# A change to a kernel

A Trainium2 kernel in raw Bass. Each change is traced through the code before it is run; then its result is given, and at the end why.

## The inputs

From the reference program:

~~~python
kernel_name = 'mk_macaron_d1_jaxref_r8_aea259'
_drawn_inputs = setup_inputs
def setup_inputs(seed: int=0):
    np.random.seed(seed)
    _w = jnp.asarray
    def _L0_attn_setup():
        import jax, jax.numpy as jnp
        import numpy as np
        NUM_HEADS = 16
        key = jax.random.key(seed)
        ks = jax.random.split(key, 11)
        B, S, D = (4, 128, 128)
        M = 128
        hd = D // NUM_HEADS
        s = 0.02
        return {'x': jax.random.normal(ks[0], (B, S, D), jnp.float32), 'Wq': jax.random.normal(ks[1], (D, D), jnp.float32) * s, 'bq': jax.random.normal(ks[2], (D,), jnp.float32) * s, 'Wk': jax.random.normal(ks[3], (D, D), jnp.float32) * s, 'bk': jax.random.normal(ks[4], (D,), jnp.float32) * s, 'Wv': jax.random.normal(ks[5], (D, D), jnp.float32) * s, 'bv': jax.random.normal(ks[6], (D,), jnp.float32) * s, 'Wo': jax.random.normal(ks[7], (D, D), jnp.float32) * s, 'bo': jax.random.normal(ks[8], (D,), jnp.float32) * s, 'rel_k': jax.random.normal(ks[9], (2 * M + 1, hd), jnp.float32), 'rel_v': jax.random.normal(ks[10], (2 * M + 1, hd), jnp.float32)}
    _L0_attn_in = _L0_attn_setup()
    def _L0_ffn_setup():
        import jax, jax.numpy as jnp
        import numpy as np
        HIDDEN = 128
        INTER = 512
        key = jax.random.key(seed)
        k1, k2, k3, k4, k5 = jax.random.split(key, 5)
        hidden_states = jax.random.normal(k1, (4, 256, HIDDEN), dtype=jnp.float32)
        W1 = jax.random.normal(k2, (HIDDEN, INTER), dtype=jnp.float32) * (1.0 / np.sqrt(HIDDEN))
        b1 = jax.random.normal(k3, (INTER,), dtype=jnp.float32) * 0.02
        W2 = jax.random.normal(k4, (INTER, HIDDEN), dtype=jnp.float32) * (1.0 / np.sqrt(INTER))
        b2 = jax.random.normal(k5, (HIDDEN,), dtype=jnp.float32) * 0.02
        return {'hidden_states': hidden_states, 'W1': W1, 'b1': b1, 'W2': W2, 'b2': b2}
    _L0_ffn_in = _L0_ffn_setup()
    _d = {'L0_attn_x': _L0_attn_in['x'], 'L0_attn_Wq': _L0_attn_in['Wq'], 'L0_attn_bq': _L0_attn_in['bq'], 'L0_attn_Wk': _L0_attn_in['Wk'], 'L0_attn_bk': _L0_attn_in['bk'], 'L0_attn_Wv': _L0_attn_in['Wv'], 'L0_attn_bv': _L0_attn_in['bv'], 'L0_attn_Wo': _L0_attn_in['Wo'], 'L0_attn_bo': _L0_attn_in['bo'], 'L0_attn_rel_k': _L0_attn_in['rel_k'], 'L0_attn_rel_v': _L0_attn_in['rel_v'], 'L0_ffn_W1': _L0_ffn_in['W1'], 'L0_ffn_b1': _L0_ffn_in['b1'], 'L0_ffn_W2': _L0_ffn_in['W2'], 'L0_ffn_b2': _L0_ffn_in['b2']}
    _x0 = _d['L0_attn_x']
    _d['L0_attn_x'] = jax.random.normal(jax.random.fold_in(jax.random.key(seed), 1), (8, 512, 128), dtype=_x0.dtype)
    del _x0
    return _d
def setup_inputs(seed=0):
    import zlib
    import numpy as np
    out = dict(_drawn_inputs(seed))
    spreads = {}
    factors = {'L0_attn_Wq': 6.465,
     'L0_attn_bq': 8.0,
     'L0_attn_Wk': 8.0,
     'L0_attn_bk': 8.0,
     'L0_attn_Wv': 7.096,
     'L0_attn_bv': 8.0,
     'L0_attn_bo': 3.181,
     'L0_attn_rel_k': 5.117,
     'L0_ffn_b1': 5.104,
     'L0_ffn_b2': 3.433}
    for name, (base, spread) in spreads.items():
        noise = np.random.default_rng([zlib.crc32(name.encode()), seed]).standard_normal(out[name].shape)
        drawn = base * np.exp(spread * noise) if base else spread * noise
        out[name] = jnp.asarray(drawn.astype(out[name].dtype))
    for name, factor in factors.items():
        out[name] = (out[name] * factor).astype(out[name].dtype)
    return out
~~~

## The kernel

This version passes the check below. Parts that the changes do not touch are left out, as marked.

~~~python
from contextlib import ExitStack
import numpy as np
import concourse.bass as bass
from concourse import mybir
F32 = mybir.dt.float32
BF16 = mybir.dt.bfloat16
ALU = mybir.AluOpType
ACT = mybir.ActivationFunctionType
AX = mybir.AxisListType
RMAX = bass.bass_isa.ReduceOp.max
P = 128
B, S, D = 8, 512, 128
H, HD = 16, 8
INTER = 512
REL = 128
NC = S // P
UQ = 32
UPG = P // UQ
UPB = S // UQ
COLS = H * UQ
EPS = 1e-5
SCALE = float(HD) ** -0.5
PAIRS = [(0, 0), (0, 1), (0, 2), (1, 0), (1, 1), (1, 2), (2, 0), (2, 1)]
NP = len(PAIRS)
Q_ROWS = [slice(0, 3), slice(3, 6), slice(6, 8)]
K_ROWS = [slice(0, 7, 3), slice(1, 8, 3), slice(2, 6, 3)]
HALF = NP * HD
TR0, TRW = 512, 1024
TV0 = 2 * P - 1
TVW = 3 * P
OCT = 8
NO = P // OCT
SUM_ROW = 3 * HD
def seat(h):
    return (h // 3, h % 3, 0) if h < 12 else (h - 12, 0, 1)
BY_QUADRANT = sorted(range(H), key=lambda h: (seat(h)[2], seat(h)[1], seat(h)[0]))
UP, DOWN = 1, 2
LAST_T = 3 * NC
KEYS, QUERIES, VALUES = LAST_T + 1, LAST_T + 2, LAST_T + 3
NSTAGE = LAST_T + 4
def by_act(k):
    return sum(1 for s in range(k + 1) if s <= LAST_T and s % 3 != DOWN or s in (KEYS, QUERIES))
ACT_STAGES = by_act(NSTAGE - 1)
def stages_at(t):
    if t % 2 == 0 and 2 <= t <= 2 * NC + 2:
        return [(3 * t // 2 - 3,), (3 * t // 2 - 2,), (3 * t // 2 - 1,)]
    return [(), (VALUES,) if t == VALUES_AT else (), ()]
NORMS = NC + 1
VALUES_AT = 2 * NC + 3
K_SLOT = 2 * NC + 3
Q_SLOT = 2 * NC + 3
QEO_SLOT = Q_SLOT + 2
V_RAW_SLOT = VALUES_AT + 1
V_SLOT = 3
TAIL = 10
def constants():
    p = np.arange(P)
    ident = np.eye(P, dtype=np.float32)
    sel = np.zeros((P, 3, 32), np.float32)
    for place in range(3):
        sel[p, place, HD * place + p % HD] = 1
    spread = np.zeros((P, 2, P), np.float32)
    for region in range(2):
        place = (p % 32) // HD if region == 0 else 0 * p
        spread[p - p % 32 + SUM_ROW + np.where(place < 3, place, 0), region, p] = 1
    own = np.zeros((P, 2, OCT), np.float32)
    own[p, p // 64, 7 - (p % 64) // 8] = 1
    part = np.zeros((P, 3), np.float32)
    part[p, [PAIRS[r % NP][1] for r in p]] = 1
    return np.ascontiguousarray(np.concatenate(
        [ident, spread.reshape(P, -1), sel.reshape(P, -1), own.reshape(P, -1), part], axis=1))
CW = constants().shape[1]
ZEROED = 7
def build(nc, x, wqT, wkT, wvT, woT, bq, bk, bv, bo, relkT, relv, w1, b1, w2, b2, cst, out):
    with ExitStack() as ctx:
        def sb(name, shape, dt=F32):
            return ctx.enter_context(nc.sbuf_tensor(name, shape, dt))
        def ps(name, shape):
            return ctx.enter_context(nc.psum_tensor(name, shape, F32))
        def sem(name):
            return ctx.enter_context(nc.semaphore(name))
        stack_k = nc.dram_tensor("stack_k", (2, H, HD, NP, S), BF16).ap()
        stack_q = nc.dram_tensor("stack_q", (2, H, HD, NP, S), BF16).ap()
        stack_qe = nc.dram_tensor("stack_qe", (2, H, HD, NP, S), BF16).ap()
        stack_qo = nc.dram_tensor("stack_qo", (2, H, HD, NP, S), BF16).ap()
        relv_ext = nc.dram_tensor("relv_ext", (2 * TV0 + 1, HD), F32).ap()
        w1_sb = sb("w1_sb", [P, INTER])
        w2_sb = sb("w2_sb", [P, NC, D])
        wq_sb, wk_sb, wv_sb = (sb(n, [P, D]) for n in ("wq_sb", "wk_sb", "wv_sb"))
        wo_sb = sb("wo_sb", [P, 2, D])
        b1_sb = sb("b1_sb", [P, NC])
        bq_sb, bk_sb = sb("bq_sb", [P, 1]), sb("bk_sb", [P, 1])
        bv_sb, bo_sb, b2_sb = sb("bv_sb", [P, D]), sb("bo_sb", [P, D]), sb("b2_sb", [P, D])
        b2_half = sb("b2_half", [P, D])
        relv_far = sb("relv_far", [P, 2, HD])
        cst_sb = sb("cst_sb", [P, CW])
        ident = cst_sb[:, 0:P]
        spread = cst_sb[:, P:3 * P].rearrange("p (a b) -> p a b", a=2)
        sel = cst_sb[:, 3 * P:3 * P + 96].rearrange("p (a b) -> p a b", a=3)
        own = cst_sb[:, 3 * P + 96:3 * P + 96 + 2 * OCT].rearrange("p (a b) -> p a b", a=2)
        part = cst_sb[:, 3 * P + 96 + 2 * OCT:CW]
        tr = sb("tr", [P, TRW], BF16)
        tv = sb("tv", [P, TVW * HD])
        x_in = sb("x_in", [P, NC, D])
# ... lines 105 to 119 left out
        qf, kf = sb("qf", [P, S]), sb("kf", [P, S])
        qp, kp = sb("qp", [P, 3, S], BF16), sb("kp", [P, 3, S], BF16)
# ... lines 122 to 129 left out
        mtmp = sb("mtmp", [P, 2, H, UQ])
        mx = [sb(f"mx{i}", [P, COLS]) for i in range(2)]
        mall = [sb(f"mall{i}", [P, COLS]) for i in range(2)]
        rown = sb("rown", [P, H, P])
        trf = rown[:, 0:TRW // P, :].rearrange("p a b -> p (a b)")
        trr = rown[:, TRW // P:2 * TRW // P, :].rearrange("p a b -> p (a b)")
        trp = mtmp[:, 0].rearrange("p h q -> p (h q)").bitcast(BF16)
        o_sb, rden, attT = (sb(n, [P, 2, P]) for n in ("o_sb", "rden", "attT"))
        ps_s = ps("ps_s", [P, NC * COLS])
        ps_r = ps("ps_r", [P, 512])
        ps_o = ps("ps_o", [P, 512])
        ps_a = ps("ps_a", [P, 512])
        ps_b = ps("ps_b", [P, 512])
        c_loaded = sem("c_loaded")
# ... lines 144 to 155 left out
        q_split, k_split = sem("q_split"), sem("k_split")
# ... lines 157 to 159 left out
        k_stored, q_stored = sem("k_stored"), sem("q_stored")
# ... lines 161 to 166 left out
        shifted = sem("shifted")
        exped = sem("exped")
        v_used = sem("v_used")
        rel_done = sem("rel_done")
        masked = sem("masked")
        o_done = sem("o_done")
        o_copied, spread_done = sem("o_copied"), sem("spread_done")
        wo_zeroed, ones_set = sem("wo_zeroed"), sem("ones_set")
        rden_made, att_made = sem("rden_made"), sem("att_made")
        post_mm = sem("post_mm")
        x2_made = sem("x2_made")
        xn3T_made, h3_made = sem("xn3T_made"), sem("h3_made")
        xf_made, fin_made = sem("xf_made"), sem("fin_made")
# ... lines 180 to 182 left out
        out_t = out.rearrange("b (t p) d -> b t p d", p=P)
        loads = [
            (w1_sb[:], w1), (w2_sb[:], w2.rearrange("(c p) d -> p c d", p=P)),
            (wq_sb[:], wqT), (wk_sb[:], wkT), (wv_sb[:], wvT),
            (b1_sb[:], b1), (bq_sb[:], bq), (bk_sb[:], bk),
            (bv_sb[:], bv), (bo_sb[:], bo), (b2_sb[:], b2), (cst_sb[:], cst),
        ]
        NEARW = 2 * REL + 1
# ... lines 191 to 193 left out
                loads.append((trf[HALF * n + NP * d:HALF * n + NP * (d + 1), j0:j0 + NEARW],
                              relkT[d:d + 1, :].to_broadcast([NP, NEARW])))
        far_rows = [relv[0:1, :], relv[2 * REL:2 * REL + 1, :]]
        N_LOADS = len(loads) + 3 + 8
        block = ctx.enter_context(nc.Block())
        def every_batch(e, body, tail):
            body(0, 0, True)
            with e.Fori(0, (B - 2) // 2) as n:
                body(2 * n + 1, 1, True)
                body(2 * n + 2, 0, True)
            body(B - 1, 1, False)
            tail(B - 1)
        def at_least(e, s, n):
            if not isinstance(n, int) or n > 0:
                e.wait_ge(s, n)
        def stands_alone(e):
            e.sem_inc(wait_held, 1)
        def live(G):
            return not isinstance(G, int) or 0 <= G < B * NC
        @block.sync
        def _(sp):
            sp.dma_start(x_in[:], x_t[0]).then_inc(x_loaded, 16)
            mid = TV0 - REL
            sp.dma_start(relv_ext[mid:mid + NEARW, :], relv).then_inc(ext_made, 16)
            sp.dma_start(relv_ext[0:mid, :], bass.AP(relv.tensor, 0, [[0, mid], [1, HD]])).then_inc(ext_made, 16)
            sp.dma_start(relv_ext[mid + NEARW:, :],
                         bass.AP(relv.tensor, 2 * REL * HD, [[0, mid], [1, HD]])).then_inc(ext_made, 16)
            for dst, src in loads:
                sp.dma_start(dst, src).then_inc(c_loaded, 16)
            sp.wait_ge(wo_zeroed, 1)
            for quad in range(4):
                sp.dma_start(wo_sb[32 * quad:32 * quad + SUM_ROW, 0, :],
                             woT[SUM_ROW * quad:SUM_ROW * (quad + 1), :]).then_inc(c_loaded, 16)
                sp.dma_start(wo_sb[32 * quad:32 * quad + HD, 1, :],
                             woT[4 * SUM_ROW + HD * quad:4 * SUM_ROW + HD * (quad + 1), :]).then_inc(c_loaded, 16)
            for n in range(2):
                sp.dma_start(relv_far[:, n, :],
                             bass.AP(relv.tensor, n * 2 * REL * HD, [[0, P], [1, HD]])).then_inc(c_loaded, 16)
            sp.wait_ge(ext_made, 48)
            sp.dma_start(tv[:], bass.AP(relv_ext.tensor, 0, [[HD, P], [1, TVW * HD]])).then_inc(c_loaded, 16)
            def store_stacks(b, par):
                at_least(sp, k_split, 4 * b + 4)
                for i, pairs in enumerate(K_ROWS):
                    sp.dma_start(stack_k[par].rearrange("h d c s -> (h d) c s")[:, pairs],
                                 kp[:, i:i + 1, :].to_broadcast([P, len(range(NP)[pairs]), S])).then_inc(k_stored, 16)
                at_least(sp, qeo_made, b + 1)
                for i, pairs in enumerate(Q_ROWS):
                    for dst, src in ((stack_q, qp), (stack_qe, qe), (stack_qo, qo)):
                        sp.dma_start(dst[par].rearrange("h d c s -> (h d) c s")[:, pairs],
                                     src[:, i:i + 1, :].to_broadcast([P, len(range(NP)[pairs]), S])
                                     ).then_inc(q_stored, 16)
                sp.wait_ge(k_stored, 48 * (b + 1))
                for hp in range(2):
                    sp.dma_start(k2[par][HALF * hp:HALF * hp + HALF],
                                 stack_k[par].rearrange("(a hp) d c s -> hp (d c) a s", hp=2)[hp]).then_inc(k_ready, 16)
                sp.wait_ge(q_stored, 144 * (b + 1))
            def load_queries(b, par, g):
                at_least(sp, scored, 4 * UPG * (NC * b + g - 1))
                q = slice(P * g, P * g + P)
                for hp in range(2):
                    rows = slice(HALF * hp, HALF * hp + HALF)
                    sp.dma_start(qh[rows, g % 2].rearrange("r (a hp) q -> r hp a q", hp=2)[:, hp],
                                 stack_q[par].rearrange("(a hp) d c s -> hp (d c) a s", hp=2)[hp][:, :, q]
                                 ).then_inc(q_ready[g % 2], 16)
                    sp.dma_start(qq[rows, g % 2],
                                 (stack_qe, stack_qo)[hp][par].rearrange("h d c s -> (d c) h s")[:, :, q]
                                 ).then_inc(q_ready[g % 2], 16)
            def store_out(b, back):
                G = NC * b - back
                if not live(G):
                    return
                at_least(sp, fin_made, G + 1)
                stands_alone(sp)
                bb, g = b - (back + NC - 1) // NC, (-back) % NC
                sp.dma_start(out_t[bb, g], out_sb[g % 2][:]).then_inc(out_stored[g % 2], 16)
# ... lines 269 to 272 left out
            def body(b, par, more):
                if more:
                    at_least(sp, x1_made, 2 * NC * (b + 1))
                    stands_alone(sp)
                    sp.dma_start(x_in[:], x_t[b + 1]).then_inc(x_loaded, 16)
                store_out(b, 3)
                load_queries(b, par, 2)
                store_out(b, 2)
                load_queries(b, par, 3)
                store_out(b, 1)
                if more:
                    store_stacks(b + 1, 1 - par)
                    load_queries(b + 1, 1 - par, 0)
                store_out(b, 0)
                if more:
                    load_queries(b + 1, 1 - par, 1)
            def tail(b):
                for back in (-1, -2, -3):
                    store_out(b, back)
                for i in range(2):
                    sp.wait_ge(out_stored[i], 16 * B * NC // 2)
            every_batch(sp, body, tail)
        @block.tensor
        def _(pe):
            def stage(b, k):
                n = NSTAGE * b + k
                m, part_k = divmod(k, 3)
                if k <= LAST_T and part_k == 0:
                    if m == 0:
                        at_least(pe, v_made, b)
                    else:
                        at_least(pe, xn_made[1], NC * b + m)
                    if m < NC:
                        at_least(pe, xn_made[0], NC * b + m + 1)
                else:
                    at_least(pe, pre_act, ACT_STAGES * b + by_act(k - 1))
                if k == VALUES:
                    for c in range(NC):
                        mm = pe.matmul(ps_a[:, P * c:P * c + P], xn2T[:, P * c:P * c + P], wv_sb[:],
                                       start=True, stop=True)
                elif k > LAST_T:
                    mm = pe.matmul(ps_a[:], (wk_sb if k == KEYS else wq_sb)[:], xn2T[:], start=True, stop=True)
                elif part_k == 0:
                    if m < NC:
                        mm = pe.transpose(ps_a[:, 0:P], xn1[:], ident)
                    if m > 0:
                        mm = pe.transpose(ps_a[:, P:2 * P], xn2[:], ident)
                elif part_k == UP:
                    for i in range(NC):
                        mm = pe.matmul(ps_a[:, P * i:P * i + P], w1_sb[:, P * i:P * i + P], xn1T[:],
                                       start=True, stop=True)
                else:
                    for i in range(NC):
                        mm = pe.matmul(ps_a[:, 0:D], hT[:, i, :], w2_sb[:, i, :], start=(i == 0), stop=(i == NC - 1))
                mm.then_inc(pre_mm, 1)
# ... lines 328 to 354 left out
            def values(b, g, G, half):
                if half == 0:
                    at_least(pe, exped, UPG * (G + 1))
                    at_least(pe, o_copied, G)
                if g == 0:
                    at_least(pe, v_laid, 8 * b + 4 * half + 4)
                for c in range(2 * half, 2 * half + 2):
                    v = v_far if abs(c - g) > 1 else v_pad
                    for n, h in enumerate(BY_QUADRANT):
                        quad, _, region = seat(h)
                        mm = pe.matmul(ps_o[32 * quad:32 * quad + 32, P * region:P * region + P], v[:, c, h, :],
                                       w[g % 2][:, c, h, :], start=(c == 0 and n < 4), stop=False,
                                       skip_group_check=True)
                if half == 1:
                    mm.then_inc(v_used, 1)
            def spread_sums(G):
                at_least(pe, o_copied, G + 1)
                at_least(pe, fin_made, G)
                for region in range(2):
                    mm = pe.matmul(ps_b[:, P * region:P * region + P], spread[:, region, :], o_sb[:, region, :],
                                   start=True, stop=True)
                mm.then_inc(spread_done, 1)
            def relative(g, G, half, ops=range(NO // 4)):
                at_least(pe, masked, 2 * G + half)
                at_least(pe, exped, UPG * G + 2 * (half + 1))
                for op in ops:
                    near = [c for c in range(NC) if abs(c - g) <= 1]
                    for c in near:
                        for jj in range(2):
                            oc = NO // 2 * half + 2 * op + jj
                            i0 = P * (c - g) - OCT * oc + TV0 - (OCT - 1)
                            mm = pe.matmul(ps_r[64 * jj:64 * jj + 64, P * op:P * op + P],
                                           tv[:, HD * i0:HD * (i0 + OCT)],
                                           w[g % 2][:, c, :, OCT * oc:OCT * oc + OCT],
                                           start=(c == near[0]), stop=(c == near[-1]))
                if ops[-1] == NO // 4 - 1:
                    mm.then_inc(rel_done, 1)
            def select(G):
                at_least(pe, masked, 2 * G + 2)
                for h in BY_QUADRANT:
                    quad, place, region = seat(h)
                    mm = pe.matmul(ps_o[32 * quad:32 * quad + 32, P * region:P * region + P], sel[:, place, :],
                                   rown[:, h, :], start=False, stop=(region == 1), skip_group_check=True)
                mm.then_inc(o_done, 1)
            def after(G, k):
                if k == 0:
                    at_least(pe, att_made, G + 1)
                    for region in range(2):
                        mm = pe.matmul(ps_b[:, 0:D], attT[:, region, :], wo_sb[:, region, :],
                                       start=(region == 0), stop=(region == 1))
                elif k == 1:
                    at_least(pe, xn_made[2], G + 1)
                    mm = pe.transpose(ps_b[:, 0:P], xn3[:], ident)
                elif k == 2:
                    at_least(pe, xn3T_made, G + 1)
                    for i in range(NC):
                        mm = pe.matmul(ps_b[:, P * i:P * i + P], w1_sb[:, P * i:P * i + P], xn3T[:],
                                       start=True, stop=True)
                else:
                    at_least(pe, h3_made, G + 1)
                    for i in range(NC):
                        mm = pe.matmul(ps_b[:, 0:D], h3T[:, i, :], w2_sb[:, i, :], start=(i == 0), stop=(i == NC - 1))
                mm.then_inc(post_mm, 1)
            def slot(b, par, t, more):
                g, j = divmod(t, UPG)
                G = NC * b + g
# ... lines 421 to 433 left out
                    if live(G - 2):
                        select(G - 2)
                elif j == 1:
                    if live(G - 2):
                        spread_sums(G - 2)
                    if live(G - 1):
                        relative(vg, G - 1, 0, range(2, NO // 4))
                        values(vb, vg, G - 1, 0)
                elif j == 2:
                    if live(G - 1):
                        values(vb, vg, G - 1, 1)
                    if live(G - 2):
                        after(G - 2, 0)
                else:
                    if live(G - 2):
                        after(G - 2, 1)
                    if live(G - 1):
                        relative(vg, G - 1, 1)
                    if live(G - 2):
                        after(G - 2, 2)
                for k in end:
                    stage(b + 1, k)
            pe.wait_ge(c_loaded, 16 * N_LOADS)
            for k in range(NSTAGE):
                stage(0, k)
            pe.wait_ge(tr_step, 11)
            def body(b, par, more):
                for t in range(UPB):
                    slot(b, par, t, more)
            def tail(b):
                for t in range(UPB, UPB + TAIL):
                    slot(b, 1, t, False)
            every_batch(pe, body, tail)
        @block.scalar
        def _(act):
            def stage(b, k):
                if by_act(k) == by_act(k - 1):
                    return
                at_least(act, pre_mm, NSTAGE * b + k + 1)
                m, part_k = divmod(k, 3)
                if k == KEYS:
                    at_least(act, k_split, 4 * b)
                    ins = act.activation(kf[:], ps_a[:], ACT.Identity, bias=bk_sb[:, 0:1])
                elif k == QUERIES:
                    at_least(act, q_split, 4 * b)
                    ins = act.activation(qf[:], ps_a[:], ACT.Identity, bias=bq_sb[:, 0:1])
                elif part_k == 0:
                    if m < NC:
                        ins = act.copy(xn1T[:], ps_a[:, 0:P])
                    if m > 0:
                        ins = act.copy(xn2T[:, P * (m - 1):P * m], ps_a[:, P:2 * P])
                else:
                    for i in range(NC):
                        ins = act.activation(hT[:, i, :], ps_a[:, P * i:P * i + P], ACT.Relu, bias=b1_sb[:, i:i + 1])
                ins.then_inc(pre_act, 1)
            def evacuate(b, t):
                g, j = divmod(t, UPG)
                u, G = UPB * b + t, NC * b + g
                if j == 0:
                    at_least(act, rel_done, 2 * G - 2)
                for pair in range(2):
                    at_least(act, scored, 4 * u + 2 * pair + 2)
                    dst = w[g % 2][:, 2 * pair:2 * pair + 2, :, UQ * j:UQ * j + UQ].rearrange("p c h q -> p (c h) q")
                    src = ps_s[:, 2 * COLS * pair:2 * COLS * (pair + 1)].rearrange("p (a q) -> p a q", q=UQ)
                    act.copy(dst, src).then_inc(evacuated, 1)
            def exponent(u, t):
                g, j = divmod(t % UPB, UPG)
                at_least(act, shifted, u + 1)
                v = w[g % 2][:, :, :, UQ * j:UQ * j + UQ].rearrange("p c h q -> p (c h) q")
                act.activation(v, v, ACT.Exp, scale=SCALE).then_inc(exped, 1)
            def even_odd(b):
                at_least(act, q_split, 4 * b + 4)
                at_least(act, q_stored, 144 * b)
                for i, dst in enumerate((qe, qo)):
                    ins = act.copy(dst[:].rearrange("p a (s two) -> p a s two", two=2)[:, :, :, i],
                                   qp[:].rearrange("p a (s two) -> p a s two", two=2)[:, :, :, i])
                ins.then_inc(qeo_made, 1)
            def slot(b, t, more):
                g, j = divmod(t, UPG)
                G = NC * b + g
# ... lines 514 to 541 left out
            def body(b, par, more):
                for t in range(UPB):
                    slot(b, t, more)
            def tail(b):
                for t in range(UPB, UPB + TAIL):
                    slot(b, t, False)
            every_batch(act, body, tail)
        @block.vector
        def _(dve):
            def statistics(i, n, src):
                dve.bn_stats(st[:, i, :], src).then_inc(stats[i], 1)
                at_least(dve, stats[i], 2 * n + 1)
                stands_alone(dve)
                dve.bn_aggr(mv[:, i, :], st[:, i, :]).then_inc(stats[i], 1)
            def normalise(i, src, dst):
                dve.tensor_scalar(dst, src, mv[:, i, 0:1], rstd[:, i:i + 1],
                                  ALU.subtract, ALU.mult).then_inc(xn_made[i], 1)
# ... lines 559 to 577 left out
            def norm_apply(b, par, m):
                at_least(dve, rstd_made[0], NORMS * b + m + 1)
                if m > 0:
                    normalise(1, x1[par][:, m - 1, :], xn2[:])
                if m < NC:
                    normalise(0, x_in[:, m, :], xn1[:])
            def stage(b, k):
                if k == QUERIES:
                    at_least(dve, pre_act, ACT_STAGES * b + by_act(k))
                    at_least(dve, q_stored, 144 * b)
                    dve.tensor_copy(qp[:, 0, :], qf[:]).then_inc(q_split, 1)
                    at_least(dve, q_split, 4 * b + 1)
                    dve.tensor_tensor(qf[:], qf[:], qp[:, 0, :], ALU.subtract).then_inc(q_split, 1)
                    at_least(dve, q_split, 4 * b + 2)
                    dve.tensor_copy(qp[:, 1, :], qf[:]).then_inc(q_split, 1)
                    at_least(dve, q_split, 4 * b + 3)
                    dve.tensor_tensor(qp[:, 2, :], qf[:], qp[:, 1, :], ALU.subtract).then_inc(q_split, 1)
                elif k == VALUES:
                    at_least(dve, pre_mm, NSTAGE * b + k + 1)
                    at_least(dve, v_laid, 8 * b)
                    dve.tensor_tensor(v_raw[:], ps_a[:].rearrange("p (c d) -> p c d", c=NC),
                                      bv_sb[:].unsqueeze(1).to_broadcast([P, NC, D]), ALU.add).then_inc(v_made, 1)
            def chunk_max(b, t):
                g, j = divmod(t, UPG)
                u = UPB * b + t
                at_least(dve, evacuated, 2 * u + 2)
                v = w[g % 2][:, :, :, UQ * j:UQ * j + UQ]
                at_least(dve, maxed, u)
                dve.tensor_tensor(mtmp[:].rearrange("p c h q -> p (c h) q"),
                                  v[:, 0:2].rearrange("p c h q -> p (c h) q"),
                                  v[:, 2:4].rearrange("p c h q -> p (c h) q"), ALU.max).then_inc(mtmp_made, 1)
                at_least(dve, mtmp_made, u + 1)
                dve.tensor_tensor(mx[t % 2][:], mtmp[:, 0].rearrange("p h q -> p (h q)"),
                                  mtmp[:, 1].rearrange("p h q -> p (h q)"), ALU.max).then_inc(maxed, 1)
            def shift(u, t):
                g, j = divmod(t % UPB, UPG)
                at_least(dve, max_known, u + 1)
                v = w[g % 2][:, :, :, UQ * j:UQ * j + UQ]
                m = mall[t % 2][:].rearrange("p (h q) -> p h q", h=H).unsqueeze(1).to_broadcast([P, NC, H, UQ])
                dve.tensor_tensor(v, v, m, ALU.subtract).then_inc(shifted, 1)
            def mask(G, half):
                at_least(dve, rel_done, 2 * G + half + 1)
                if half == 0:
                    at_least(dve, o_done, G)
                r = ps_r[:].rearrange("p (o h q) -> p h o q", h=H, q=OCT)
                for jj in range(2):
                    dst = rown[:, :, 64 * half:64 * half + 64].rearrange("p h (o j q) -> p h o j q", j=2, q=OCT)[:, :, :, jj]
                    m = own[:, jj, :].unsqueeze(1).unsqueeze(1).to_broadcast([P, H, 4, OCT])
                    ins = dve.tensor_tensor(dst, r, m, ALU.mult)
                ins.then_inc(masked, 1)
            def attention(G):
                at_least(dve, spread_done, G + 1)
                dve.reciprocal(rden[:].rearrange("p r q -> p (r q)"), ps_b[:, 0:2 * P]).then_inc(rden_made, 1)
                at_least(dve, rden_made, G + 1)
                dve.tensor_tensor(attT[:], o_sb[:], rden[:], ALU.mult).then_inc(att_made, 1)
            def residual(G, g, par):
                at_least(dve, post_mm, 4 * G + 1)
                dve.tensor_tensor(xa[:], ps_b[:, 0:D], bo_sb[:], ALU.add).then_inc(x2_made, 1)
                at_least(dve, x2_made, 2 * G + 1)
                dve.tensor_tensor(x2[g % 2][:], xa[:], x1[par][:, g, :], ALU.add).then_inc(x2_made, 1)
                at_least(dve, x2_made, 2 * G + 2)
                statistics(2, G, x2[g % 2][:])
                at_least(dve, stats[2], 2 * G + 2)
                dve.tensor_scalar(var[:, 2:3], mv[:, 2, 1:2], EPS, None, ALU.add).then_inc(var_made[1], 1)
            def finish(G, g, b_last):
                at_least(dve, post_mm, 4 * G + 4)
                dve.scalar_tensor_tensor(out=xf[:], in0=ps_b[:, 0:D], scalar=0.5, in1=x2[g % 2][:],
                                         op0=ALU.mult, op1=ALU.add).then_inc(xf_made, 1)
                at_least(dve, xf_made, G + 1)
                at_least(dve, out_stored[g % 2], 16 * (2 * b_last + g // 2))
                dve.tensor_tensor(out_sb[g % 2][:], xf[:], b2_half[:], ALU.add).then_inc(fin_made, 1)
            def slot(b, par, t, more):
                g, j = divmod(t, UPG)
                G = NC * b + g
                def back(n):
                    q, place = divmod(g - n, NC)
                    return place, (par + q) % 2, b + q
# ... lines 655 to 679 left out
                    chunk_max(b, t)
                if t <= UPB and not (isinstance(b, int) and UPB * b + t == 0):
                    shift(UPB * b + t - 1, t - 1)
            dve.memset(wo_sb[:], 0.0).then_inc(wo_zeroed, 1)
            dve.memset(qe[:], 0.0).then_inc(zeroed, 1)
            dve.memset(qo[:], 0.0).then_inc(zeroed, 1)
            dve.memset(mv[:], 1.0).then_inc(zeroed, 1)
            dve.wait_ge(c_loaded, 16 * N_LOADS)
            dve.tensor_scalar(b2_half[:], b2_sb[:], 0.5, None, ALU.mult).then_inc(half_made, 1)
            dve.wait_ge(zeroed, ZEROED)
            for m in range(NORMS):
# ... lines 691 to 716 left out
            def body(b, par, more):
                for t in range(UPB):
                    slot(b, par, t, more)
            def tail(b):
                for t in range(UPB, UPB + TAIL):
                    slot(b, 1, t, False)
            every_batch(dve, body, tail)
        @block.gpsimd
        def _(pool):
            def split_keys(b, part):
                if part == 0:
                    at_least(pool, pre_act, ACT_STAGES * b + by_act(KEYS))
                    at_least(pool, k_stored, 48 * b)
                    stands_alone(pool)
                    pool.tensor_copy(kp[:, 0, :], kf[:]).then_inc(k_split, 1)
                    at_least(pool, k_split, 4 * b + 1)
                    pool.tensor_tensor(kf[:], kf[:], kp[:, 0, :], ALU.subtract).then_inc(k_split, 1)
                else:
                    at_least(pool, k_split, 4 * b + 2)
                    stands_alone(pool)
                    pool.tensor_copy(kp[:, 1, :], kf[:]).then_inc(k_split, 1)
                    at_least(pool, k_split, 4 * b + 3)
                    pool.tensor_tensor(kp[:, 2, :], kf[:], kp[:, 1, :], ALU.subtract).then_inc(k_split, 1)
            def sum_values(b, n):
                at_least(pool, v_made, b + 1)
                src = v_raw[:, 2 * n:2 * n + 2, :].rearrange("p c (h d) -> p (c h) d", d=HD)
                dst = v_sum[:, 2 * n:2 * n + 2, :].rearrange("p c (h d) -> p (c h) d", d=HD)
                far = relv_far[:, n, :].unsqueeze(1).to_broadcast([P, 2 * H, HD])
                pool.tensor_tensor(dst, src, far, ALU.add).then_inc(v_sums, 1)
            def lay_values(b, n):
                src, dst = ((v_raw, v_pad), (v_sum, v_far))[n]
                at_least(pool, v_used, NC * b)
                at_least(pool, v_sums, 2 * b + 2)
                stands_alone(pool)
                for place in range(4):
                    lo, hi, step = (place, 12, 3) if place < 3 else (12, H, 1)
                    c0 = HD * (place % 3)
                    pool.tensor_copy(
                        dst[:, :, lo:hi:step, c0:c0 + HD],
                        src[:].rearrange("p c (h d) -> p c h d", d=HD)[:, :, lo:hi:step, :]).then_inc(v_laid, 1)
            def root(i, n):
                cols = (slice(0, 2), slice(2, 3))[i]
                at_least(pool, var_made[i], n + 1)
                pool.tensor_tensor(rstd[:, cols], var[:, cols], minus_half[:, 0:2 - i], ALU.pow).then_inc(rstd_made[i], 1)
            def slot(b, t, more):
                u = UPB * b + t
                g, j = divmod(t, UPG)
                G = NC * b + g
# ... lines 765 to 797 left out
            def body(b, par, more):
                for t in range(UPB):
                    slot(b, t, more)
            def tail(b):
                for t in range(UPB, UPB + TAIL):
                    slot(b, t, False)
            every_batch(pool, body, tail)
def kernel(**inputs):
# ... lines 806 to 808 left out
    def rows(v):
        return np.broadcast_to(v, (P, v.shape[0]))
# ... lines 811 to 821 left out
    args = [nc.dram_tensor(k, v.shape, mybir.dt.from_np(v.dtype), kind="ExternalInput").ap()
            for k, v in arrays.items()]
    out = nc.dram_tensor("out", (B, S, D), F32, kind="ExternalOutput").ap()
# ... lines 825 to 828 left out
~~~

## The check

Each version is built for the chip and then run in the instruction-level simulator with its race detector on. The run must end, and the outputs must be finite and agree with the reference within bounds. A version can fail by a data race, a semaphore race, a deadlock, NaN or inf, wrong values, a read of memory that it has not written, or a refusal by the build. The simulator fills memory that was never written with NaN and refuses most reads of bytes that still belong to an earlier tile. The race detector takes semaphore waits and drains, with what follows from them, as order. Queue order serves between TensorE's matmuls and transposes, except in the row-tile case below; on another engine it does not order a compute instruction's write after an earlier compute instruction's read, whatever the distance. It also counts as data races, when nothing orders them, two engines on one PSUM bank and 32-partition quadrant, reads included; two matmuls from different row tiles of one tiling mode into one bank and quadrant; and two Pool instructions in which different Q7 cores both read or both write the same 16 partitions, the cores being counted from each operand's start partition. A wait on an engine's compute instruction covers its earlier compute instructions. Most reads of SBUF or PSUM bytes last written under another tensor's name are refused, padding included.

## Change 1, to the kernel above

~~~diff
--- before.py
+++ after.py
@@ -49,7 +49,7 @@
 VALUES_AT = 2 * NC + 3
 K_SLOT = 2 * NC + 3
 Q_SLOT = 2 * NC + 3
-QEO_SLOT = Q_SLOT + 2
+QEO_SLOT = Q_SLOT + 1
 V_RAW_SLOT = VALUES_AT + 1
 V_SLOT = 3
 TAIL = 10
@@ -60,15 +60,18 @@
     for place in range(3):
         sel[p, place, HD * place + p % HD] = 1
     spread = np.zeros((P, 2, P), np.float32)
-    for region in range(2):
-        place = (p % 32) // HD if region == 0 else 0 * p
-        spread[p - p % 32 + SUM_ROW + np.where(place < 3, place, 0), region, p] = 1
-    own = np.zeros((P, 2, OCT), np.float32)
-    own[p, p // 64, 7 - (p % 64) // 8] = 1
+    gather = np.zeros((P, 2, P), np.float32)
+    for h in range(H):
+        quad, place, region = seat(h)
+        for d in range(HD):
+            spread[32 * quad + SUM_ROW + place, region, HD * h + d] = 1
+            gather[32 * quad + HD * place + d, region, HD * h + d] = 1
+    own = np.zeros((P, OCT), np.float32)
+    own[p, 7 - (p % 64) // 8] = 1
     part = np.zeros((P, 3), np.float32)
     part[p, [PAIRS[r % NP][1] for r in p]] = 1
     return np.ascontiguousarray(np.concatenate(
-        [ident, spread.reshape(P, -1), sel.reshape(P, -1), own.reshape(P, -1), part], axis=1))
+        [ident, spread.reshape(P, -1), gather.reshape(P, -1), sel.reshape(P, -1), own, part], axis=1))
 CW = constants().shape[1]
 ZEROED = 7
 def build(nc, x, wqT, wkT, wvT, woT, bq, bk, bv, bo, relkT, relv, w1, b1, w2, b2, cst, out):
@@ -86,8 +89,7 @@
         relv_ext = nc.dram_tensor("relv_ext", (2 * TV0 + 1, HD), F32).ap()
         w1_sb = sb("w1_sb", [P, INTER])
         w2_sb = sb("w2_sb", [P, NC, D])
-        wq_sb, wk_sb, wv_sb = (sb(n, [P, D]) for n in ("wq_sb", "wk_sb", "wv_sb"))
-        wo_sb = sb("wo_sb", [P, 2, D])
+        wq_sb, wk_sb, wv_sb, wo_sb = (sb(n, [P, D]) for n in ("wq_sb", "wk_sb", "wv_sb", "wo_sb"))
         b1_sb = sb("b1_sb", [P, NC])
         bq_sb, bk_sb = sb("bq_sb", [P, 1]), sb("bk_sb", [P, 1])
         bv_sb, bo_sb, b2_sb = sb("bv_sb", [P, D]), sb("bo_sb", [P, D]), sb("b2_sb", [P, D])
@@ -96,9 +98,10 @@
         cst_sb = sb("cst_sb", [P, CW])
         ident = cst_sb[:, 0:P]
         spread = cst_sb[:, P:3 * P].rearrange("p (a b) -> p a b", a=2)
-        sel = cst_sb[:, 3 * P:3 * P + 96].rearrange("p (a b) -> p a b", a=3)
-        own = cst_sb[:, 3 * P + 96:3 * P + 96 + 2 * OCT].rearrange("p (a b) -> p a b", a=2)
-        part = cst_sb[:, 3 * P + 96 + 2 * OCT:CW]
+        gather = cst_sb[:, 3 * P:5 * P].rearrange("p (a b) -> p a b", a=2)
+        sel = cst_sb[:, 5 * P:5 * P + 96].rearrange("p (a b) -> p a b", a=3)
+        own = cst_sb[:, 5 * P + 96:5 * P + 96 + OCT]
+        part = cst_sb[:, 5 * P + 96 + OCT:CW]
         tr = sb("tr", [P, TRW], BF16)
         tv = sb("tv", [P, TVW * HD])
         x_in = sb("x_in", [P, NC, D])
@@ -130,11 +133,12 @@
         mtmp = sb("mtmp", [P, 2, H, UQ])
         mx = [sb(f"mx{i}", [P, COLS]) for i in range(2)]
         mall = [sb(f"mall{i}", [P, COLS]) for i in range(2)]
-        rown = sb("rown", [P, H, P])
-        trf = rown[:, 0:TRW // P, :].rearrange("p a b -> p (a b)")
-        trr = rown[:, TRW // P:2 * TRW // P, :].rearrange("p a b -> p (a b)")
-        trp = mtmp[:, 0].rearrange("p h q -> p (h q)").bitcast(BF16)
-        o_sb, rden, attT = (sb(n, [P, 2, P]) for n in ("o_sb", "rden", "attT"))
+        rown = sb("rown", [P, H, NO // 2, OCT])
+        trf = w[1][:, 0, 0:H // 2, :].rearrange("p a b -> p (a b)")
+        trr = w[1][:, 0, H // 2:H, :].rearrange("p a b -> p (a b)")
+        trp = w[1][:, 1, 0:H // 4, :].rearrange("p a b -> p (a b)").bitcast(BF16)
+        o_sb = sb("o_sb", [P, 2, P])
+        rden, attT = sb("rden", [P, P]), sb("attT", [P, P])
         ps_s = ps("ps_s", [P, NC * COLS])
         ps_r = ps("ps_r", [P, 512])
         ps_o = ps("ps_o", [P, 512])
@@ -170,8 +174,8 @@
         rel_done = sem("rel_done")
         masked = sem("masked")
         o_done = sem("o_done")
-        o_copied, spread_done = sem("o_copied"), sem("spread_done")
-        wo_zeroed, ones_set = sem("wo_zeroed"), sem("ones_set")
+        o_copied, compacted = sem("o_copied"), sem("compacted")
+        ones_set = sem("ones_set")
         rden_made, att_made = sem("rden_made"), sem("att_made")
         post_mm = sem("post_mm")
         x2_made = sem("x2_made")
@@ -183,7 +187,7 @@
         out_t = out.rearrange("b (t p) d -> b t p d", p=P)
         loads = [
             (w1_sb[:], w1), (w2_sb[:], w2.rearrange("(c p) d -> p c d", p=P)),
-            (wq_sb[:], wqT), (wk_sb[:], wkT), (wv_sb[:], wvT),
+            (wq_sb[:], wqT), (wk_sb[:], wkT), (wv_sb[:], wvT), (wo_sb[:], woT),
             (b1_sb[:], b1), (bq_sb[:], bq), (bk_sb[:], bk),
             (bv_sb[:], bv), (bo_sb[:], bo), (b2_sb[:], b2), (cst_sb[:], cst),
         ]
@@ -194,7 +198,7 @@
                 loads.append((trf[HALF * n + NP * d:HALF * n + NP * (d + 1), j0:j0 + NEARW],
                               relkT[d:d + 1, :].to_broadcast([NP, NEARW])))
         far_rows = [relv[0:1, :], relv[2 * REL:2 * REL + 1, :]]
-        N_LOADS = len(loads) + 3 + 8
+        N_LOADS = len(loads) + 3
         block = ctx.enter_context(nc.Block())
         def every_batch(e, body, tail):
             body(0, 0, True)
@@ -220,19 +224,13 @@
                          bass.AP(relv.tensor, 2 * REL * HD, [[0, mid], [1, HD]])).then_inc(ext_made, 16)
             for dst, src in loads:
                 sp.dma_start(dst, src).then_inc(c_loaded, 16)
-            sp.wait_ge(wo_zeroed, 1)
-            for quad in range(4):
-                sp.dma_start(wo_sb[32 * quad:32 * quad + SUM_ROW, 0, :],
-                             woT[SUM_ROW * quad:SUM_ROW * (quad + 1), :]).then_inc(c_loaded, 16)
-                sp.dma_start(wo_sb[32 * quad:32 * quad + HD, 1, :],
-                             woT[4 * SUM_ROW + HD * quad:4 * SUM_ROW + HD * (quad + 1), :]).then_inc(c_loaded, 16)
             for n in range(2):
                 sp.dma_start(relv_far[:, n, :],
                              bass.AP(relv.tensor, n * 2 * REL * HD, [[0, P], [1, HD]])).then_inc(c_loaded, 16)
             sp.wait_ge(ext_made, 48)
             sp.dma_start(tv[:], bass.AP(relv_ext.tensor, 0, [[HD, P], [1, TVW * HD]])).then_inc(c_loaded, 16)
             def store_stacks(b, par):
-                at_least(sp, k_split, 4 * b + 4)
+                at_least(sp, k_split, 3 * b + 3)
                 for i, pairs in enumerate(K_ROWS):
                     sp.dma_start(stack_k[par].rearrange("h d c s -> (h d) c s")[:, pairs],
                                  kp[:, i:i + 1, :].to_broadcast([P, len(range(NP)[pairs]), S])).then_inc(k_stored, 16)
@@ -367,13 +365,14 @@
                                        skip_group_check=True)
                 if half == 1:
                     mm.then_inc(v_used, 1)
-            def spread_sums(G):
+            def compact(G):
                 at_least(pe, o_copied, G + 1)
-                at_least(pe, fin_made, G)
-                for region in range(2):
-                    mm = pe.matmul(ps_b[:, P * region:P * region + P], spread[:, region, :], o_sb[:, region, :],
-                                   start=True, stop=True)
-                mm.then_inc(spread_done, 1)
+                at_least(pe, xf_made, G)
+                for n, rows in enumerate((spread, gather)):
+                    for region in range(2):
+                        mm = pe.matmul(ps_b[:, P * n:P * n + P], rows[:, region, :], o_sb[:, region, :],
+                                       start=(region == 0), stop=(region == 1))
+                mm.then_inc(compacted, 1)
             def relative(g, G, half, ops=range(NO // 4)):
                 at_least(pe, masked, 2 * G + half)
                 at_least(pe, exped, UPG * G + 2 * (half + 1))
@@ -391,17 +390,19 @@
                     mm.then_inc(rel_done, 1)
             def select(G):
                 at_least(pe, masked, 2 * G + 2)
-                for h in BY_QUADRANT:
-                    quad, place, region = seat(h)
-                    mm = pe.matmul(ps_o[32 * quad:32 * quad + 32, P * region:P * region + P], sel[:, place, :],
-                                   rown[:, h, :], start=False, stop=(region == 1), skip_group_check=True)
+                for jj in range(2):
+                    rows = slice(64 * jj, 64 * jj + 64)
+                    for h in BY_QUADRANT:
+                        quad, place, region = seat(h)
+                        cols = ps_o[32 * quad:32 * quad + 32, P * region:P * region + P]
+                        mm = pe.matmul(cols.rearrange("r (o j q) -> r j o q", j=2, q=OCT)[:, jj],
+                                       sel[rows, place, :], rown[rows, h], start=False,
+                                       stop=(region == 1), skip_group_check=True)
                 mm.then_inc(o_done, 1)
             def after(G, k):
                 if k == 0:
                     at_least(pe, att_made, G + 1)
-                    for region in range(2):
-                        mm = pe.matmul(ps_b[:, 0:D], attT[:, region, :], wo_sb[:, region, :],
-                                       start=(region == 0), stop=(region == 1))
+                    mm = pe.matmul(ps_b[:, 0:D], attT[:], wo_sb[:], start=True, stop=True)
                 elif k == 1:
                     at_least(pe, xn_made[2], G + 1)
                     mm = pe.transpose(ps_b[:, 0:P], xn3[:], ident)
@@ -434,10 +435,11 @@
                     if live(G - 2):
                         select(G - 2)
                 elif j == 1:
-                    if live(G - 2):
-                        spread_sums(G - 2)
                     if live(G - 1):
                         relative(vg, G - 1, 0, range(2, NO // 4))
+                    if live(G - 2):
+                        compact(G - 2)
+                    if live(G - 1):
                         values(vb, vg, G - 1, 0)
                 elif j == 2:
                     if live(G - 1):
@@ -445,10 +447,12 @@
                     if live(G - 2):
                         after(G - 2, 0)
                 else:
+                    if live(G - 1):
+                        relative(vg, G - 1, 1, range(0, 2))
                     if live(G - 2):
                         after(G - 2, 1)
                     if live(G - 1):
-                        relative(vg, G - 1, 1)
+                        relative(vg, G - 1, 1, range(2, NO // 4))
                     if live(G - 2):
                         after(G - 2, 2)
                 for k in end:
@@ -472,11 +476,15 @@
                 at_least(act, pre_mm, NSTAGE * b + k + 1)
                 m, part_k = divmod(k, 3)
                 if k == KEYS:
-                    at_least(act, k_split, 4 * b)
-                    ins = act.activation(kf[:], ps_a[:], ACT.Identity, bias=bk_sb[:, 0:1])
+                    at_least(act, k_split, 3 * b)
+                    at_least(act, k_stored, 48 * b)
+                    act.activation(kf[:], ps_a[:], ACT.Identity, bias=bk_sb[:, 0:1])
+                    ins = act.activation(kp[:, 0, :], ps_a[:], ACT.Identity, bias=bk_sb[:, 0:1])
                 elif k == QUERIES:
-                    at_least(act, q_split, 4 * b)
-                    ins = act.activation(qf[:], ps_a[:], ACT.Identity, bias=bq_sb[:, 0:1])
+                    at_least(act, q_split, 3 * b)
+                    at_least(act, q_stored, 144 * b)
+                    act.activation(qf[:], ps_a[:], ACT.Identity, bias=bq_sb[:, 0:1])
+                    ins = act.activation(qp[:, 0, :], ps_a[:], ACT.Identity, bias=bq_sb[:, 0:1])
                 elif part_k == 0:
                     if m < NC:
                         ins = act.copy(xn1T[:], ps_a[:, 0:P])
@@ -502,7 +510,7 @@
                 v = w[g % 2][:, :, :, UQ * j:UQ * j + UQ].rearrange("p c h q -> p (c h) q")
                 act.activation(v, v, ACT.Exp, scale=SCALE).then_inc(exped, 1)
             def even_odd(b):
-                at_least(act, q_split, 4 * b + 4)
+                at_least(act, q_split, 3 * b + 3)
                 at_least(act, q_stored, 144 * b)
                 for i, dst in enumerate((qe, qo)):
                     ins = act.copy(dst[:].rearrange("p a (s two) -> p a s two", two=2)[:, :, :, i],
@@ -584,13 +592,10 @@
             def stage(b, k):
                 if k == QUERIES:
                     at_least(dve, pre_act, ACT_STAGES * b + by_act(k))
-                    at_least(dve, q_stored, 144 * b)
-                    dve.tensor_copy(qp[:, 0, :], qf[:]).then_inc(q_split, 1)
-                    at_least(dve, q_split, 4 * b + 1)
                     dve.tensor_tensor(qf[:], qf[:], qp[:, 0, :], ALU.subtract).then_inc(q_split, 1)
-                    at_least(dve, q_split, 4 * b + 2)
+                    at_least(dve, q_split, 3 * b + 1)
                     dve.tensor_copy(qp[:, 1, :], qf[:]).then_inc(q_split, 1)
-                    at_least(dve, q_split, 4 * b + 3)
+                    at_least(dve, q_split, 3 * b + 2)
                     dve.tensor_tensor(qp[:, 2, :], qf[:], qp[:, 1, :], ALU.subtract).then_inc(q_split, 1)
                 elif k == VALUES:
                     at_least(dve, pre_mm, NSTAGE * b + k + 1)
@@ -620,16 +625,14 @@
                 if half == 0:
                     at_least(dve, o_done, G)
                 r = ps_r[:].rearrange("p (o h q) -> p h o q", h=H, q=OCT)
-                for jj in range(2):
-                    dst = rown[:, :, 64 * half:64 * half + 64].rearrange("p h (o j q) -> p h o j q", j=2, q=OCT)[:, :, :, jj]
-                    m = own[:, jj, :].unsqueeze(1).unsqueeze(1).to_broadcast([P, H, 4, OCT])
-                    ins = dve.tensor_tensor(dst, r, m, ALU.mult)
-                ins.then_inc(masked, 1)
+                dve.tensor_tensor(rown[:, :, 4 * half:4 * half + 4, :], r,
+                                  own.unsqueeze(1).unsqueeze(1).to_broadcast([P, H, 4, OCT]),
+                                  ALU.mult).then_inc(masked, 1)
             def attention(G):
-                at_least(dve, spread_done, G + 1)
-                dve.reciprocal(rden[:].rearrange("p r q -> p (r q)"), ps_b[:, 0:2 * P]).then_inc(rden_made, 1)
+                at_least(dve, compacted, G + 1)
+                dve.reciprocal(rden[:], ps_b[:, 0:P]).then_inc(rden_made, 1)
                 at_least(dve, rden_made, G + 1)
-                dve.tensor_tensor(attT[:], o_sb[:], rden[:], ALU.mult).then_inc(att_made, 1)
+                dve.tensor_tensor(attT[:], ps_b[:, P:2 * P], rden[:], ALU.mult).then_inc(att_made, 1)
             def residual(G, g, par):
                 at_least(dve, post_mm, 4 * G + 1)
                 dve.tensor_tensor(xa[:], ps_b[:, 0:D], bo_sb[:], ALU.add).then_inc(x2_made, 1)
@@ -680,7 +683,6 @@
                     chunk_max(b, t)
                 if t <= UPB and not (isinstance(b, int) and UPB * b + t == 0):
                     shift(UPB * b + t - 1, t - 1)
-            dve.memset(wo_sb[:], 0.0).then_inc(wo_zeroed, 1)
             dve.memset(qe[:], 0.0).then_inc(zeroed, 1)
             dve.memset(qo[:], 0.0).then_inc(zeroed, 1)
             dve.memset(mv[:], 1.0).then_inc(zeroed, 1)
@@ -726,16 +728,12 @@
             def split_keys(b, part):
                 if part == 0:
                     at_least(pool, pre_act, ACT_STAGES * b + by_act(KEYS))
-                    at_least(pool, k_stored, 48 * b)
-                    stands_alone(pool)
-                    pool.tensor_copy(kp[:, 0, :], kf[:]).then_inc(k_split, 1)
-                    at_least(pool, k_split, 4 * b + 1)
                     pool.tensor_tensor(kf[:], kf[:], kp[:, 0, :], ALU.subtract).then_inc(k_split, 1)
-                else:
-                    at_least(pool, k_split, 4 * b + 2)
+                    at_least(pool, k_split, 3 * b + 1)
                     stands_alone(pool)
                     pool.tensor_copy(kp[:, 1, :], kf[:]).then_inc(k_split, 1)
-                    at_least(pool, k_split, 4 * b + 3)
+                else:
+                    at_least(pool, k_split, 3 * b + 2)
                     pool.tensor_tensor(kp[:, 2, :], kf[:], kp[:, 1, :], ALU.subtract).then_inc(k_split, 1)
             def sum_values(b, n):
                 at_least(pool, v_made, b + 1)
~~~

### Trace

1. Hunks in order.
- `QEO_SLOT` goes from `Q_SLOT + 2` (13) to `Q_SLOT + 1` (12).
- Constants: `spread` is rebuilt per head, `gather` [P,2,P] is added, `own` loses its jj axis, and the slices of `cst_sb` move.
- `wo_sb` becomes [P,D] and is loaded by one entry in `loads`. The eight piecewise DMAs, the memset and `wo_zeroed` go.
- `rown` becomes [P,H,8,8]. `trf`, `trr` and `trp` move into `w[1]`. `rden` and `attT` become [P,P].
- `spread_done` becomes `compacted`. `spread_sums` becomes `compact`, four matmuls into ps_b that wait on `xf_made`.
- `select` becomes two passes of 64 rows into ps_o. `after(G, 0)` becomes one matmul.
- PE slot order: `relative` comes before `compact` at j=1 and is split in two at j=3.
- ACT writes `kp[:, 0]` and `qp[:, 0]` itself. The split counts go from 4 to 3 per batch on ACT, DVE, Pool and SP.
- `mask` becomes one op, and `attention` reads both halves of ps_b.

2. Constants. Widths in the concatenation: ident 128, spread 256, gather 256, sel 96, own 8, part 3. The views start at 0, P, 3P, 5P, 5P+96 and 5P+104, so they agree. For h=0, `seat` is (0,0,0): spread row 24, gather rows 0..7, columns 0..7. For h=11 it is (3,2,0): row 122, gather rows 112..119, columns 88..95. For h=15 it is (3,0,1): row 120 in region 1, columns 120..127. Every column 8h+d receives one denominator row and one value row, and `attT` comes out in the plain order that an untouched `woT` needs.

3. Load count. `N_LOADS = len(loads) + 3`: two `relv_far` DMAs and `tv` make three, and `wo_sb` is inside `loads`. Nothing waits for `wo_zeroed` in the printed lines any more, and its producer went too. The count closes.

4. Table scratch in `w[1]`. If `w` is [P,NC,H,P] in F32, as its indexing suggests (its declaration is left out), `w[1][:, 0, 0:8, :]` gives 1024 columns, equal to TRW, and four heads give 512 words, or 1024 BF16. Can attention data overwrite it too early? `w[1]` is first written by `evacuate` at g=1, after `scored`, and PE issues its scores only after `pe.wait_ge(tr_step, 11)`. The lines that fill the unloaded parts of the table are left out. What is printed orders the reuse.

5. `compact`. It waits `o_copied` G+1 and `xf_made` G. The last read of ps_b for G-1 is the `scalar_tensor_tensor` in `finish`, which increments `xf_made`; the `fin_made` op reads only `xf` and `b2_half`. So the weaker wait suffices. For n=0 the start clears the bank's written-bits, region 1 accumulates, and n=1 starts again. The Trainium skill's PSUM page says only bits are cleared, not data, and group 0 is finished by then. `attention` waits `compacted` and has one PSUM input per instruction; `after(G, 0)` waits `att_made`, after both reads. Closed.

6. Key and query splits. At KEYS ACT waits `k_split` 3b and `k_stored` 48b, then writes `kf` and `kp[:, 0]`; the one increment on the second instruction covers the first. Pool makes three increments: subtract (3b+1), copy (3b+2, after waiting 3b+1), subtract (3b+3, after waiting 3b+2). SP waits 3b+3. DVE counts the same for `q_split`. Does ACT's write of `qp[:, 0]` follow its own earlier read in `even_odd`? Queue order would not serve, but `q_stored` 144b follows SP's wait on `qeo_made` b, which follows that read. Closed.

7. `QEO_SLOT` at 12. `stages_at(10)` yields stages 12, 13, 14, so QUERIES is issued at t=10, and `Q_SLOT` is 11. `even_odd` waits `q_split` 3b+3 from work of DVE slot 11. That wait looks back; the slot bodies that place the call are left out. No cycle shows.

8. `mask` and the layout. Row p carries jj = p//64, and `own[p, 7-(p%64)//8]` keeps its diagonal. `rown[p, h, 4*half+op, q]` stands for query 64·half+16·op+8·jj+q. In `select`, `"r (o j q) -> r j o q"` at jj gives column 16·o+8·jj+q with o=4·half+op. The two agree, shapes [32,8,8] against [64,8,8], and `sel` picks d = p%8 in either half. Values would be right.

9. `select` as TensorE runs it. For jj=0 the operands are `sel[0:64, place, :]` and `rown[0:64, h]`: K=64, row tile starting at row 0. For jj=1 both start at partition 64, hence row tile 64. The TensorE page of the Trainium skill says the row position follows from where `lhsT` and `rhs` start in SBUF. Outputs are `ps_o[32*quad:32*quad+32, ...]`, the same for both jj apart from interleaved columns of one 512-word bank.

10. By hand. `BY_QUADRANT` sorts by region, place, quad: heads 0,3,6,9, then 1,4,7,10, then 2,5,8,11, then 12..15. The jj=0 pass ends with heads 12,13,14,15 in quadrants 0,1,2,3. The jj=1 pass begins with head 0 in quadrant 0, four matmuls after head 12 wrote quadrant 0 from row tile 0. Same tiling mode (64 rows by 32 columns), same bank, same quadrant, different row tile.

11. Does anything order them? The only wait is `at_least(pe, masked, 2 * G + 2)` ahead of both loops, and the only increment is `o_done` after the last matmul. No semaphore or drain stands between the passes. The PSUM page states that different row tiles cannot access one bank at the same time and that software must synchronise them; queue order is excepted for exactly this case. Disjoint columns do not help, since the conflict is by bank and quadrant. The removed form used all 128 rows, one row tile, so queue order covered it.

12. Other column tiles. `relative` writes `ps_r[64*jj:...]` with K=128, so its two outputs differ in column tile and quadrants, not in row tile. Its split at j=3 keeps ops 0,1 then 2,3, and `rel_done` fires only when `ops[-1]` is 3. `values` also runs with K=128. Neither adds a row-tile pair.

13. Forecast. Arithmetic, counts and reuse of `w[1]` hold on the printed lines. The one fault is in `select`: every live G issues 32 matmuls from two row tiles into each quadrant of the `ps_o` bank with nothing between the two passes, on every schedule, first at G=0. The run is expected to stop there with a data race on PSUM; a refusal of the 64-row tile by the build is a distant second.

Verdict before the run: it fails with a data race (chance of passing: 6 in 100).

### Result

The version failed with a data race.

~~~text
PsumBankConflict: PSUM bank conflict (core 0): PE WRITE(ps_o) and the earlier PE WRITE(ps_o) both use PSUM bank 5, partitions 0-31, and nothing orders them: the earlier instruction is PE instruction #871 and engine PE is only synchronized with PE instructions through #761. PSUM collision: two Tensor Engine matmuls from different row tiles (stationary operands at SBUF partitions 0 and 64, tiling mode 64x32) write the same PSUM bank quadrant (partitions 0-31 and 0-31) without ordering. The PE array runs different row tiles of one tiling mode concurrently; on trn2 this is NRT error 1004 (PSUM_COLLISION) at 4 or more fp32 columns per matmul and silently wrong sums at 1-2 columns.
Prior Instruction I-1354 :  PE Matmult out=[dt.float32@ps_o_set+128:[[512, 32], [16, 8], [1, 8]]] in=[dt.float32@rown_set+768:[[1024, 64], [1, 64]], dt.float32@cst_sb_set+640:[[747, 64], [1, 32]]] start_tensor_calc=False stop_tensor_calc=True tile_size=(64, 32) tile_position=(0, 0) 
Current Instruction I-1358 :  PE Matmult out=[dt.float32@ps_o_set+8:[[512, 32], [16, 8], [1, 8]]] in=[dt.float32@rown_set+65536:[[1024, 64], [1, 64]], dt.float32@cst_sb_set+48448:[[747, 64], [1, 32]]] start_tensor_calc=False stop_tensor_calc=False tile_size=(64, 32) tile_position=(64, 0) 
~~~

## Trying a fix

Steps 10 and 11 found this: I-1354 is head 12's jj=0 matmul (row tile 0), I-1358 head 0's jj=1 matmul (row tile 64), both in ps_o bank 5, partitions 0-31. A semaphore wait between the passes is to supply the order; the 64-row split stays.

~~~diff
--- before.py
+++ after.py
@@ -174,5 +174,5 @@
         rel_done = sem("rel_done")
         masked = sem("masked")
-        o_done = sem("o_done")
+        o_done, top_done = sem("o_done"), sem("top_done")
         o_copied, compacted = sem("o_copied"), sem("compacted")
         ones_set = sem("ones_set")
@@ -399,5 +399,7 @@
                                        sel[rows, place, :], rown[rows, h], start=False,
                                        stop=(region == 1), skip_group_check=True)
-                mm.then_inc(o_done, 1)
+                    mm.then_inc((top_done, o_done)[jj], 1)
+                    if jj == 0:
+                        at_least(pe, top_done, G + 1)
             def after(G, k):
                 if k == 0:
~~~

The last jj=0 matmul increments `top_done` and TensorE waits for G+1 before row tile 64 begins, which covers all earlier jj=0 writes. The next jj=0 pass follows `o_done` through `masked`. One semaphore replaces the removed `wo_zeroed`, and each live G increments it once. The remaining risk is a second fault first reached after `select`, in `compact`, the reordered TensorE slot or the earlier `even_odd`, whose calls are partly left out. Chance of passing: 84 in 100.

The patched version passed the check.

The pass confirms that the wait on `top_done` orders the two passes, so the patch cures the fault in the simulator; the patched version was not run on a chip. It gives up the overlap of the two passes across row tiles and keeps the rest of the change. A selector zeroed outside each half, used over all 128 rows, should also do, with more constants; it was not run. The hunks for `QEO_SLOT` and `compact` passed only together with the rest.

## Why change 1 failed

Two row tiles of one tiling mode may not access one PSUM bank and quadrant at once, even at disjoint columns, and queue order does not serve between them; the check and the Trainium skill's PSUM page say so. Before the change, `select` used all 128 rows, one row tile, so queue order was enough.

A chip would be harmed: the message and the PSUM page give error 1004 at 4 or more fp32 columns, and these matmuls write 64.

The trace in hindsight. The forecast was right, and steps 9 to 11 decided it. Step 1 says that `attention` reads both halves of `ps_b`, which is false: it reads columns 0 to 127 and 128 to 255 of 512, which together are the first half. Step 13 is false where it says "issues 32 matmuls from two row tiles into each quadrant"; 32 is the total over four quadrants, so each gets 8. Steps 4 and 7 rested partly on left-out lines, as they say; the pass of the patched version, which leaves those hunks alone, settles them for the simulator, along with the split counts, constants and `compact`.

To carry over. When two matmuls come from different row tiles of one tiling mode, as after a split of a 128-row matmul into row slices, check whether they write the same PSUM bank and quadrant, and whether semaphore waits or drains, with what follows from them, order the second after the first.
